# A change to a kernel

A Trainium2 kernel in Tile for eight cores. Each change is traced through the code before it is run; then its result is given, and at the end why.

## The inputs

From the reference program:

~~~python
kernel_name = 'mk_macaron_d1_jaxref_r8_d4d0e9'
~~~

The reference program's inputs, by name, type and shape, before any split over the cores:

~~~text
L0_attn_hidden_states: bfloat16 [2, 1024, 128]
L0_attn_mu_x: bfloat16 [128]
L0_attn_W_x1: bfloat16 [160, 128]
L0_attn_W_x2: bfloat16 [128, 160]
L0_attn_x_bias: bfloat16 [5, 128]
L0_attn_W_r: bfloat16 [64, 128]
L0_attn_W_k: bfloat16 [64, 128]
L0_attn_W_v: bfloat16 [128, 128]
L0_attn_W_g: bfloat16 [128, 128]
L0_attn_A_w: bfloat16 [64, 128]
L0_attn_B_w: bfloat16 [64, 64]
L0_attn_b_w: bfloat16 [64]
L0_attn_bonus: bfloat16 [4, 16]
L0_attn_gn_weight: bfloat16 [128]
L0_attn_gn_bias: bfloat16 [128]
L0_attn_W_o: bfloat16 [128, 128]
L0_ffn_router_w: bfloat16 [8, 128]
L0_ffn_w1: bfloat16 [8, 512, 128]
L0_ffn_b1: bfloat16 [8, 512]
L0_ffn_w2: bfloat16 [8, 128, 512]
L0_ffn_b2: bfloat16 [8, 128]
~~~

## The kernel

This version passes the check below. Parts that the changes do not touch are left out, as marked.

~~~python
import numpy as np
import ml_dtypes
import concourse.bass as bass
from concourse import masks, mybir
BF = mybir.dt.bfloat16
F32 = mybir.dt.float32
ALU = mybir.AluOpType
ACTF = mybir.ActivationFunctionType
PSUM = bass.MemoryType.PSUM
AX = mybir.AxisListType.X
GROUPS = [list(range(8))]
EPS = 1e-5
ONE = 96
def input_shard_spec():
    every = ("core_a", "core_b", "hbm")
    return {
        "L0_attn_hidden_states": ("core_a", ("core_b", "hbm"), None),
        "L0_ffn_w1": (every, None, None),
        "L0_ffn_w2": (every, None, None),
        "L0_ffn_b1": (every, None),
    }
def _constants():
    bf = ml_dtypes.bfloat16
    eye = np.eye(128)
    head = np.arange(128) // 32
    same = (head[:, None] == head[None, :]).astype(np.float64)
    center = eye - same / 32.0
    mean32 = same / 32.0
    vh = np.arange(128) // 64
    hk = (np.arange(128) % 64) // 16
    sel = np.zeros((128, 144))
    sel[np.arange(128), hk * 32 + vh * 16 + 15] = 1.0
    col_h = np.arange(128) // 32
    col_vh = (np.arange(128) % 32) // 16
    bmask = ((hk[:, None] == col_h[None, :]) & (vh[:, None] == col_vh[None, :])).astype(np.float64)
    hsum = (hk[:, None] == col_h[None, :]).astype(np.float64)
    dup = np.zeros((128, 128))
    dup[np.arange(64), np.arange(64)] = 1.0
    dup[np.arange(64), 64 + np.arange(64)] = 1.0
    rest = np.concatenate([center, mean32, bmask, hsum, dup, sel], axis=1)
    prev = np.zeros((8, 8))
    mask = np.zeros((8, 8))
    for r in range(8):
        if r % 4:
            prev[r, r - 1] = 1.0
        for q in range(8):
            mask[r, q] = float(q // 4 == r // 4 and q < r)
    return rest.astype(bf), prev.astype(bf), mask.astype(np.float32)
def kernel(tc, ins, outs):
    nc = tc.nc
    pe, ve, ac, gp, sy = nc.tensor, nc.vector, nc.scalar, nc.gpsimd, nc.sync
    I = {k.replace("L0_", ""): v for k, v in ins.items()}
    rest_np, prev_np, mask_np = _constants()
    rest_d = nc.inline_tensor(rest_np, name="c_rest")
    prev_d = nc.inline_tensor(prev_np, name="c_prev")
    mask_d = nc.inline_tensor(mask_np, name="c_mask")
    pid = sy.partition_id()
    from contextlib import ExitStack
    es = ExitStack()
    with es:
        cp = es.enter_context(tc.tile_pool(name="const", bufs=1))
        wk = es.enter_context(tc.tile_pool(name="work", bufs=2))
        pp = es.enter_context(tc.tile_pool(name="psum", bufs=1, space=PSUM))
        def sb(shape, dt, name):
            return cp.tile(shape, dt, name=name)
        def ps(name, shape, dt, tag, bufs):
            return pp.tile(shape, dt, name=name, tag=tag, bufs=bufs)
        def psA(name, shape=(128, 512), dt=F32):
            return ps(name, list(shape), dt, "A", 3)
        def psB(name, shape=(128, 512), dt=F32):
            return ps(name, list(shape), dt, "B", 2)
        def psC(name, shape=(128, 512), dt=F32):
            return ps(name, list(shape), dt, "C", 2)
        def psD(name, shape=(128, 256), dt=F32):
            return ps(name, list(shape), dt, "D", 1)
        xin = I["attn_hidden_states"]
        x0 = sb([128, 2, 128], BF, "x0")
# ... lines 78 to 89 left out
        gp.memset(b2n[:], 0.0)
        sy.dma_start(out=w1n[:], in_=I["ffn_w1"][0].rearrange("(p q) c -> p q c", q=4))
        sy.dma_start(out=w2n[:], in_=I["ffn_w2"][0])
        sy.dma_start(out=b1c[:], in_=I["ffn_b1"][0:1, :].rearrange("o (p q) -> (o p) q", q=4))
        sy.dma_start(out=x0[:].rearrange("p j c -> p (j c)"), in_=xin[0, :, :].rearrange("(p j) c -> p (j c)", j=2))
        sy.dma_start(out=rw[:], in_=I["ffn_router_w"][:, :])
        ac.preload_act_table_set("natural_log_exp_and_others")
        rest = sb([128, 784], BF, "rest")
        center = rest[:, 0:128]
        mean32 = rest[:, 128:256]
        bmask = rest[:, 256:384]
        hsum = rest[:, 384:512]
        dup = rest[0:64, 512:640]
        def sel(j):
            return rest[:, 640 + 15 - j:640 + 15 - j + 128]
        wx1a = sb([128, 128], BF, "wx1a")
        wx1b = sb([32, 128], BF, "wx1b")
        wx2 = sb([128, 160], BF, "wx2")
        wr = sb([64, 128], BF, "wr")
        wkk = sb([64, 128], BF, "wkk")
        wv = sb([128, 128], BF, "wv")
        wg = sb([128, 128], BF, "wg")
        aw = sb([64, 128], BF, "aw")
        bw = sb([64, 64], BF, "bw")
        wo = sb([128, 128], BF, "wo")
        vrow = sb([8, 128], BF, "vrow")
        brow = sb([2, 64], BF, "brow")
        prevsel = sb([8, 1], BF, "prevsel")
        rmask = sb([128, 8], F32, "rmask")
        sy.dma_start(out=vrow[0:1, :], in_=I["attn_mu_x"][:].unsqueeze(0))
        sy.dma_start(out=rest[:], in_=rest_d[:, :])
        sy.dma_start(out=wv[:], in_=I["attn_W_v"][:, :])
        sy.dma_start(out=vrow[1:6, :], in_=I["attn_x_bias"][:, :])
        sy.dma_start(out=wr[:], in_=I["attn_W_r"][:, :])
        sy.dma_start(out=wkk[:], in_=I["attn_W_k"][:, :])
        sy.dma_start(out=wg[:], in_=I["attn_W_g"][:, :])
        sy.dma_start(out=aw[:], in_=I["attn_A_w"][:, :])
        sy.dma_start(out=bw[:], in_=I["attn_B_w"][:, :])
        sy.dma_start(out=b2n[0:8, :], in_=I["ffn_b2"][:, :])
        sy.dma_start(out=brow[0:1, :], in_=I["attn_b_w"][:].unsqueeze(0))
        sy.dma_start(out=brow[1:2, :], in_=I["attn_bonus"][:, :].rearrange("h k -> (h k)").unsqueeze(0))
        sy.dma_start(out=vrow[6:7, :], in_=I["attn_gn_weight"][:].unsqueeze(0))
        sy.dma_start(out=vrow[7:8, :], in_=I["attn_gn_bias"][:].unsqueeze(0))
        sy.dma_start(out=wo[:], in_=I["attn_W_o"][:, :])
        sy.dma_start(out=prevsel[:], in_=prev_d[bass.ds(pid, 1), :].rearrange("o r -> r o"))
        sy.dma_start(out=rmask[:], in_=mask_d[bass.ds(pid, 1), :].broadcast_to([128, 8]))
        epst = sb([128, 1], F32, "epst")
        ve.memset(epst[:], EPS)
        ones64 = sb([128, 64], F32, "ones64")
        suf = sb([128, 4, 64], F32, "suf")
        pre = sb([128, 4, 64], F32, "pre")
        sstf = sb([128, 1058], BF, "sst")
        sst = sstf[:, 0:1056].rearrange("p (j b) -> p j b", b=66)
        pb = sb([128, 65], F32, "pb")
        dp = sb([128, 16], F32, "dp")
        xna = sb([128, 2, 128], BF, "xna")
        xnc = sb([128, 2, 128], BF, "xnc")
        o128 = sb([128, 128], BF, "o128")
        epsrow = [sb([128, 130], BF, f"epsrow{q}") for q in range(2)]
        halo_all = sb([8, 128], F32, "halo_all")
        recv = sb([128, 8, 16], F32, "recv")
        recvd = sb([128, 8], F32, "recvd")
        def warm(n, cols=512):
            pw_ = psD("p_warm", (128, 512))
            for _ in range(n):
                pe.matmul(pw_[:, 0:cols], dmy[:, 0:128], dmy[:, 0:cols], start=True, stop=True)
        def warmb(n, cols=256):
            if n:
                pw_ = psB("p_warmb")
                for _ in range(n):
                    pe.matmul(pw_[:, 0:cols], dmy[:, 0:128], dmy[:, 0:cols], start=True, stop=True)
        def w1t(e, fc):
            return wall[:, fc, e, 0:128]
        def w2t(e, fc):
            return wall[:, fc, e, 128:256]
        ET = mybir.EngineType
        every = sb([128, 8, 256], BF, "every")
        cc = es.enter_context(tc.collective(
            replica_groups=GROUPS, sems=13, shared_outs=[wall[:], halo_all[:], recvd[:], recv[:], every[:]]))
        def spread(k, dst, src, repeat="R p f -> S p R f"):
            inc = cc.remote_dma_broadcast_einops(dst, src, remote_sem=cc.sems[k], repeat=repeat)
            cc.wait_inc(cc.sems[k], inc, acquire=[dst])
        with tc.manual_schedule(engines={ET.PE, ET.Activation, ET.DVE, ET.Pool}):
            class FFN:
                def __init__(self, src, srct, tagn, g1):
                    self.src, self.srct, self.t, self.g1 = src, srct, tagn, g1
                    self.ht = {}
                    self.xt = {}
                    self.pr = {}
                    self.xs = None
                    self.banks = {}
                def scale(self, xn):
                    self.xn = xn
                    for j in range(2):
                        ve.tensor_scalar(xn[:, j, :], self.src[:, j * 128:(j + 1) * 128], self.mv[:, j, 0:1],
                                         self.rs[:, j:j + 1], op0=ALU.subtract, op1=ALU.mult)
                    ve.memset(xn[:, :, ONE:ONE + 1], 1.0)
                def logits(self):
                    t = self.t
                    pl = psC("p_l" + t)
                    for j in range(2):
                        pe.matmul(pl[:, j * 8:(j + 1) * 8], self.srct[:, j * 128:(j + 1) * 128], rwt[:], start=True, stop=True)
                    self.lg = pl[:, 0:16].rearrange("p (j e) -> p j e", j=2)
                def top(self, between=None):
                    t, lg = self.t, self.lg
                    self.m8 = m8 = wk.tile([128, 2, 8], F32, name="m8" + t)
                    self.ex = ex = wk.tile([128, 2, 8], F32, name="ex" + t)
                    self.sel2 = sel2 = wk.tile([128, 2, 8], F32, name="sel2" + t)
                    self.selp = selp = wk.tile([128, 2, 8], F32, name="selp" + t)
                    for j in range(2):
                        ve.max(m8[:, j, :], lg[:, j, :])
                    ve.tensor_tensor(ex[:], lg, m8[:, :, 0:1].broadcast_to([128, 2, 8]), ALU.subtract)
                    if between:
                        between()
                def top2(self):
                    lg, m8, sel2, selp = self.lg, self.m8, self.sel2, self.selp
                    ve.tensor_tensor(sel2[:], lg, m8[:, :, 1:2].broadcast_to([128, 2, 8]), ALU.is_ge)
                    ve.tensor_scalar(selp[:], sel2[:], 1e-9, None, op0=ALU.max)
                def exps(self):
                    for j in range(2):
                        ac.activation(self.ex[:, j], self.ex[:, j], ACTF.Exp, scale=self.rs[:, j:j + 1])
                def gates(self, scaled=False):
                    t, ex = self.t, self.ex
                    exp_ = wk.tile([128, 2, 8], F32, name="exp" + t)
                    exs = wk.tile([128, 2, 8], F32, name="exs" + t)
                    dn = wk.tile([128, 2], F32, name="dn" + t)
                    ve.tensor_tensor(exp_[:], ex[:], self.selp[:], ALU.mult)
                    ve.tensor_tensor(exs[:], ex[:], self.sel2[:], ALU.mult)
                    ve.tensor_reduce(dn[:].unsqueeze(2), exp_[:], AX, ALU.add)
                    ve.reciprocal(dn[:], dn[:])
                    self.exs = exs
                    self.g2 = g2 = wk.tile([128, 2, 8, 2], BF, name="g2" + t)
                    dr = dn
                    if scaled:
                        dr = wk.tile([128, 2], F32, name="dr" + t)
                        ve.tensor_tensor(dr[:], dn[:], self.rs[:], ALU.mult)
                    self.dr = dr
                    ve.tensor_tensor(g2[:], exs[:].unsqueeze(3).broadcast_to([128, 2, 8, 2]),
                                     dr[:].unsqueeze(2).unsqueeze(3).broadcast_to([128, 2, 8, 2]), ALU.mult)
                    gp.tensor_tensor(self.g1[:, :, 0:8], exs[:], dn[:].unsqueeze(2).broadcast_to([128, 2, 8]), ALU.mult)
                def gatest(self):
                    pg = self.pt3[:, 4:6]
                    for j in range(2):
                        pe.transpose(pg[:, j], self.g1[:, j, :], eye)
                    self.gt = wk.tile([128, 2, 128], BF, name="gt" + self.t)
                    ac.copy(self.gt[:], pg)
                def plain(self):
                    pt = psB("p_xp" + self.t, (128, 2, 128), BF)
                    for j in range(2):
                        pe.transpose(pt[:, j, :], self.xn[:, j, :], eye)
                    self.pt = pt
                def plain_copy(self):
                    self.xp = wk.tile([128, 256], BF, name="xp" + self.t)
                    ve.tensor_copy(self.xp[:], self.pt[:].rearrange("c j t -> c (j t)"))
                def gated(self):
                    self.xg = wk.tile([128, 2, 2, 128], BF, name="xg" + self.t)
                    for j in range(2):
                        ve.tensor_tensor(
                            self.xg[:, :, j].rearrange("p e (a d) -> p e a d", d=2),
                            self.xn[:, j, :].rearrange("p (a d) -> p a d", d=2).unsqueeze(1).broadcast_to([128, 2, 64, 2]),
                            self.g2[:, j, 6:8].unsqueeze(2).broadcast_to([128, 2, 64, 2]), ALU.mult)
                def gated_t(self):
                    self.pt3 = psC("p_xg" + self.t, (128, 6, 128), BF)
                    for j in range(2):
                        for e in range(2):
                            pe.transpose(self.pt3[:, e * 2 + j], self.xg[:, e, j, :], eye)
                def gated_copy(self):
                    xt = wk.tile([128, 2, 256], BF, name="xgt" + self.t)
                    ve.tensor_copy(xt[:].rearrange("p e (j t) -> p (e j) t", j=2), self.pt3[:, 0:4])
                    for e in range(2):
                        self.xt[6 + e] = xt[:, e, :]
                def h_mm(self, step, bank, cols=slice(0, 256)):
                    kind, fc, m = step
                    for q in range(2):
                        e = 2 * m + q
                        x = self.xp if kind == "P" else self.xt[e]
                        pe.matmul(bank[q][:, q * 256 + cols.start:q * 256 + cols.stop], w1t(e, fc), x[:, cols], start=True,
                                  stop=True)
                def h_bank(self, on_dve, other=psA):
                    p = psA("p_h" + self.t)
                    return (p, other("p_hs" + self.t) if on_dve == 2 else p)
                def h(self, k, step, on_dve):
                    h = wk.tile([128, 512], BF, name="h" + self.t, bufs=6)
# ... lines 273 to 305 left out
                def h_by_tokens(self, k, step, js=(0, 1)):
                    h = wk.tile([128, 512], BF, name="h" + self.t, bufs=6)
                    kind, fc, m = step
                    for j, ps in zip(js, (psA("p_h" + self.t), psB("p_hs" + self.t))):
                        for q in range(2):
                            e = 2 * m + q
                            x = self.xp if kind == "P" else self.xt[e]
                            pe.matmul(ps[:, q * 128:(q + 1) * 128], w1t(e, fc), x[:, j * 128:(j + 1) * 128], start=True, stop=True)
                        ac.activation(h[:].rearrange("p (q j t) -> p j q t", q=2, j=2)[:, j],
                                      ps[:, 0:256].rearrange("p (q t) -> p q t", q=2), ACTF.Relu)
                    self.ht[k] = h
                def acc_mm(self, j, w, rhs, last=False):
                    start = j not in self.accs
                    if start:
                        self.accs[j] = self.new_accs[j]()
                    pe.matmul(self.accs[j][:, 0:128], w, rhs, start=start, stop=last)
                def y_half(self, k, step, j, last=False):
                    kind, fc, m = step
                    for q in range(2):
                        w = self.ht[k][:, q * 256 + j * 128:q * 256 + (j + 1) * 128]
                        self.acc_mm(j, w, w2t(2 * m + q, fc), last and q == 1)
                def gate_add(self, m, gf, js=(0, 1)):
                    g0 = 0 if gf.shape[2] == 2 else 2 * m
                    for q in range(2):
                        xs = wk.tile([128, 256], F32, name=f"xq{q}" + self.t)
                        for j in js:
                            c = slice(j * 128, j * 128 + 128)
                            ve.scalar_tensor_tensor(xs[:, c], self.ys[m][:, q * 256 + j * 128:q * 256 + (j + 1) * 128],
                                                    gf[:, j, g0 + q:g0 + q + 1], self.xs[:, c], ALU.mult, ALU.add)
                        self.xs = xs
# ... lines 336 to 356 left out
                def first(self, order, on_dve):
                    for k in range(2):
                        self.banks[k] = self.h_bank(on_dve[k], psB)
                    for j in range(2):
                        for k in range(2):
                            self.h_mm(order[k], self.banks[k], slice(j * 128, j * 128 + 128))
                def run(self, order, on_dve, lag, before, after, y_first=(), stop=None):
                    self.started = False
                    for k in range(stop or len(order) + lag):
# ... lines 366 to 376 left out
                def gate_plain(self, m):
                    self.pr[m] = pr = wk.tile([128, 2, 2, 128], BF, name="pr" + self.t)
                    for j in range(2):
                        ve.tensor_tensor(pr[:, j].rearrange("p e (a d) -> p e a d", d=2),
                                         self.ys[m][:].rearrange("p (e j a d) -> p j e a d", e=2, j=2, d=2)[:, j],
                                         self.g2[:, j, 2 * m:2 * m + 2].unsqueeze(2).broadcast_to([128, 2, 64, 2]), ALU.mult)
                def pair_sum(self, m, en):
                    self.s_ = wk.tile([128, 256], BF, name="prs" + self.t, bufs=3)
                    pr = self.pr.pop(m)
                    en.tensor_tensor(self.s_[:].rearrange("p (j c) -> p j c", j=2), pr[:, :, 0], pr[:, :, 1], ALU.add)
                def total(self, en, res=None):
                    if res is None and self.xs is None:
                        self.xs = self.s_
                        return
                    xs = wk.tile([128, 256], F32 if res is not None else BF, name="xs" + self.t)
                    en.tensor_tensor(xs[:], self.s_[:], (self.xs or res)[:], ALU.add)
                    self.xs = xs
                def bias2(self):
                    for j in range(2):
                        pe.matmul(self.acc[:, j * 128:(j + 1) * 128], self.gt[:, j, :], b2n[:], start=False, stop=False)
            vec = sb([128, 10], F32, "vec")
            mu_x, gw, gbias, b_w, bonus = vec[:, 0:1], vec[:, 6:7], vec[:, 7:8], vec[:, 8:9], vec[:, 9:10]
            mux = sb([128, 1], F32, "mux")
            omux = sb([128, 1], F32, "omux")
# ... lines 401 to 417 left out
            def prep_early(part):
                if part == 0:
                    p = pre_ps[0] = psD("p_mux", (128, 512))
                    pe.matmul(p[:, 0:1], vrow[0:1, :], eye[0:1, 0:1], start=True, stop=True)
                    pe.matmul(p[:, 128:256], wx1a[:], eye, start=True, stop=True)
                    pe.matmul(p[:, 256:288], wx1b[:], eye[0:32, 0:32], start=True, stop=True)
                    return
                p = pre_ps[1] = psC("p_wx2")
                pe.matmul(p[:, 256:384], wv[:], center, start=True, stop=True)
                pe.matmul(p[:, 0:128], wx2[:, 0:128], eye, start=True, stop=True)
                pe.matmul(p[0:32, 128:256], wx2[:, 128:160], eye, start=True, stop=True)
            def prep_early_copy(part):
                p = pre_ps[1 - part]
                if part == 0:
                    ac.copy(wvct[:], p[:, 256:384])
                    ac.copy(x2a[:], p[:, 0:128])
                    ac.copy(x2z[0:32, 4], p[0:32, 128:256])
                    for n in range(4):
                        r = slice(n * 32, n * 32 + 32)
                        gp.tensor_copy(x2z[r, n], x2a[r, :])
                    wv4 = wvct[:].rearrange("c (h u j) -> c u j h", h=4, u=2)
                    for u in range(2):
                        gp.tensor_copy(wvr[:, :, u], wv4[:, u].unsqueeze(3).broadcast_to([128, 16, 4, 16]))
                    return
                ac.copy(mux[:], p[:, 0:1])
                ac.activation(omux[:], p[:, 0:1], ACTF.Copy, scale=-1.0, bias=1.0)
                ac.mul(wx1mt[:, 0:160], p[:, 128:288], mux[:])
                ac.mul(wx1at[:, 0:160], p[:, 128:288], omux[:])
            def prep_mid():
                p = psA("p_w3")
                pe.matmul(p[:, 0:128], wr[:], dup, start=True, stop=True)
                pe.matmul(p[:, 128:256], wkk[:], dup, start=True, stop=True)
                pe.matmul(p[:, 256:384], wg[:], eye, start=True, stop=True)
                return p
            def prep_late():
                p = psD("p_w4", (128, 512))
                pe.matmul(p[:, 384:448], aw[:], eye[0:64, 0:64], start=True, stop=True)
                pe.matmul(p[:, 448:456], vrow[:], eye[0:8, 0:8], start=True, stop=True)
                for h2 in range(2):
                    pe.matmul(p[h2 * 64:(h2 + 1) * 64, 456:458], brow[:], eye[0:2, 0:2], start=True, stop=True)
                pe.matmul(p[0:64, 0:128], bw[:], dup, start=True, stop=True)
                pe.matmul(p[:, 128:384], wo[:], ec[:], start=True, stop=True)
                return p
            x0f = x0[:].rearrange("p j c -> p (j c)")
            x0t = sb([128, 256], F32, "x0t")
# ... lines 463 to 469 left out
            gp.dma_start(out=wx2[:], in_=I["attn_W_x2"][:, :])
            gp.memset(o128[:], 1.0 / 128)
            eps_hi = float(ml_dtypes.bfloat16(EPS))
            gp.memset(epsrow[0][:], eps_hi)
            gp.memset(epsrow[1][:], EPS - eps_hi)
            gp.memset(ones64[:], 1.0)
            for q in range(2):
                gp.memset(g1p[q][:], 0.0)
            gp.memset(suf[:, 3, :], 1.0)
            gp.memset(pre[:, 0, :], 1.0)
            gp.memset(sstf[:, 0:1], 0.0)
            gp.memset(pb[:, 0:1], 1.0)
            gp.memset(dp[:, 8:16], 1.0)
            warm(4)
            warm(3, 256)
            ve.tensor_scalar(ctr, eye, -1.0 / 128, None, op0=ALU.add)
            for q in (slice(0, 1), slice(1, 4)):
                n = q.stop - q.start
                ve.tensor_tensor(w1d[:, q], w1n[:, q], w1n[:, q, ONE:ONE + 1].broadcast_to([128, n, 128]), ALU.subtract)
                ve.tensor_copy(w1d[:, q, ONE:ONE + 1], b1c[:, q].unsqueeze(2))
            w2q = w2n[:].rearrange("c (p q) -> c q p", q=4)
            parts = (slice(0, 1), slice(1, 4))
            pwa = [psA("p_wa0", (128, 1, 128), BF), psA("p_wa1", (128, 3, 128), BF)]
            pwb = [psB("p_wb0", (128, 1, 128), BF), psB("p_wb1", (128, 3, 128), BF)]
            st1 = wk.tile([128, 2, 6], F32, name="sta")
            f1.mv = wk.tile([128, 2, 2], F32, name="mva")
            f1.rs = wk.tile([128, 2], F32, name="rsa")
            def wst_mm(part):
                for n, fc in enumerate(range(4)[parts[part]]):
                    pe.transpose(pwa[part][:, n, :], w1d[:, fc, :], eye)
                for n, fc in enumerate(range(4)[parts[part]]):
                    pe.transpose(pwb[part][:, n, :], w2q[:, fc], eye)
            wst_mm(0)
            ve.tensor_copy(wst[:, 0, 0, :], pwa[0][:, 0])
            ac.mul(wst[:, 0, 1, :], pwb[0][:, 0], 0.5)
            ptx = psC("p_x0t", (128, 256), BF)
            for j in range(2):
                pe.transpose(ptx[:, j * 128:(j + 1) * 128], x0[:, j, :], eye)
            ac.copy(x0t[:], ptx[:])
            prw = psC("p_rw", (128, 8), BF)
            pe.transpose(prw[:], rw[:], eye[0:8, 0:8])
            ac.copy(rwp[:], prw[:])
            for j in range(2):
                ve.bn_stats(st1[:, j, :], x0[:, j, :])
# ... lines 514 to 517 left out
            pe.matmul(prw[:, 0:8], ctr, rwp[:], start=True, stop=True)
            ac.copy(rwt[:], prw[:, 0:8])
            ac.activation(f1.rs[:], f1.mv[:, :, 1], ACTF.Ln, bias=epst[:])
            ac.activation(f1.rs[:], f1.rs[:], ACTF.Exp, scale=-0.5)
            ve.tensor_copy(wst[:, 1:4, 0, :], pwa[1][:])
            ve.tensor_scalar(wst[:, 1:4, 1, :], pwb[1][:], 0.5, None, op0=ALU.mult)
            for fc in range(4):
                spread(fc, wall[:, fc], wst[:, fc].rearrange("p a f -> p (a f)"))
# ... lines 526 to 546 left out
            order = ([("P", fc, m) for fc in range(2) for m in range(3)] + [("P", fc, m) for m in range(3) for fc in (2, 3)]
                     + [("G", fc, 3) for fc in range(4)])
            def zeros():
                gp.memset(cf[64:128], 0.0)
                gp.memset(d4z[:], 0.0)
            def half_b2():
                gp.tensor_scalar(b2n[:], b2n[:], 0.5, None, op0=ALU.mult)
            def gated1():
                f1.gated_t()
                f1.gated_copy()
            gf1 = sb([128, 2, 6], F32, "gf1")
            gp.tensor_tensor(gf1[:], f1.exs[:, :, 0:6], f1.dr[:].unsqueeze(2).broadcast_to([128, 2, 6]), ALU.mult)
            f1.xs = x0f
            relu1 = [0, 0, 0, 0, 1, 0, 1, 0, 1, 0, 0, 0, 0, 0, 0]
            f1.run(order, relu1, 2,
                   {2: [f1.gated], 5: [gated1], 8: [f1.gatest]},
                   {2: [lambda: prep_early_copy(0)], 6: [lambda: prep_early_copy(1), half_b2],
                    9: [lambda: f1.gate_add(0, gf1, (1, 0)), zeros], 11: [lambda: f1.gate_add(1, gf1, (1, 0))]},
                   (3,), stop=12)
            x1 = sb([128, 256], F32, "x1")
            x1c = sb([128, 2, 128], F32, "x1c")
            x1h = [sb([128, 2, 128], BF, f"x1h{q}") for q in range(2)]
            st = wk.tile([128, 2, 6], F32, name="stb")
            mv = wk.tile([128, 2, 2], F32, name="mvb")
            rs = wk.tile([128, 2], F32, name="rsb")
            def x1_half(j):
                q = slice(j * 128, (j + 1) * 128)
                ve.tensor_tensor(x1[:, q], f1.accs[j][:, 0:128], f1.xs[:, q], ALU.add)
                if j:
                    spread(4, halo_all[:], x1[127:128, 128:256], "R p f -> S (R p) f")
            f1.tail(order, relu1, gf1, (1, 0), x1_half)
            for j in (1, 0):
                ve.bn_stats(st[:, j, :], x1[:, j * 128:(j + 1) * 128])
            for j in (1, 0):
                ve.bn_aggr(mv[:, j, :], st[:, j, :])
            pw3 = prep_mid()
            pw4 = prep_late()
            ac.copy(w3t[:, 0:384], pw3[:, 0:384])
            ac.activation(rs[:], mv[:, :, 1], ACTF.Ln, bias=epst[:])
            ac.copy(vec[:], pw4[:, 448:458])
            ac.activation(rs[:], rs[:], ACTF.Exp, scale=-0.5)
            ac.copy(awt[:, 0:64], pw4[:, 384:448])
            ac.preload_act_table_set("exp_and_others")
            xa = sb([128, 2, 128], BF, "xa")
            warmb(9)
            hst = sb([8, 6], F32, "hst")
            hmv = sb([8, 2], F32, "hmv")
            hrs = sb([8, 1], F32, "hrs")
            hal = sb([128, 1], BF, "hal")
            ve.bn_stats(hst[:], halo_all[:])
            ve.bn_aggr(hmv[:], hst[:])
            hve = sb([8, 1], F32, "hve")
            ve.tensor_scalar(hve[:], hmv[:, 1:2], EPS, None, op0=ALU.add)
            gp.tensor_tensor(hrs[:], hve[:], mhalf[:], ALU.pow)
            gp.tensor_tensor(psr[0:8], prevsel[:], hrs[:], ALU.mult)
            ve.tensor_scalar(halc[0:8], halo_all[:], hmv[:, 0:1], None, op0=ALU.subtract)
            for j in (1, 0):
                ve.tensor_scalar(xa[:, j, :], x1[:, j * 128:(j + 1) * 128], mv[:, j, 0:1], rs[:, j:j + 1],
                                 op0=ALU.subtract, op1=ALU.mult)
            pt = [psC(f"p_xat{j}", (128, 128), BF) for j in range(2)]
            for j in (1, 0):
# ... lines 608 to 612 left out
            for j in range(2):
                gp.tensor_scalar(x1c[:, j], x1[:, j * 128:(j + 1) * 128], mv[:, j, 0:1], None, op0=ALU.subtract)
            gp.tensor_copy(x1h[0][:], x1c[:])
            gp.tensor_tensor(x1h[1][:], x1c[:], x1h[0][:], ALU.subtract)
            phl = psB("p_halo")
            pe.matmul(phl[:, 0:1], halc[:], psr[:], start=True, stop=True)
            dt_ = sb([128, 256], BF, "dt")
            ve.tensor_copy(hal[:], phl[:, 0:1])
            ve.tensor_copy(wo2[:], pw4[:, 128:384])
            ve.tensor_tensor(dt_[:, 64:256], xat[:, 0:192], xat[:, 64:256], ALU.subtract)
            ve.tensor_tensor(dt_[:, 1:64], xat[:, 192:255], xat[:, 1:64], ALU.subtract)
            ve.tensor_tensor(dt_[:, 0:1], hal[:], xat[:, 0:1], ALU.subtract)
            pz = psA("p_z0")
            pz1 = psA("p_z1")
# ... lines 627 to 637 left out
            def mu_mm(n, tile_):
                pms[n] = tile_
                pe.matmul(tile_[:, 0:256], x2z[:, n], (zt0 if n < 4 else zt1)[:], start=True, stop=True)
            def m_dve(n):
                ve.scalar_tensor_tensor(ms[n][:], pms[n][:, 0:256], vec[:, 1 + n:2 + n], dt_[:], ALU.add, ALU.mult)
            xv = sb([128, 256], BF, "xv")
            vct = sb([128, 256], BF, "vct")
# ... lines 645 to 654 left out
            def vr_mm(jj, tile_):
                pvr[jj] = tile_
                for q in range(2):
                    pe.matmul(tile_[:, q * 256:(q + 1) * 256], wvr[:, jj * 2 + q].rearrange("c u h k -> c (u h k)"), xv[:],
                              start=True, stop=True)
            def vr_ev(jj, copy):
                copy(vr[:, jj * 2:jj * 2 + 2, :], pvr[jj][:].rearrange("p (j t) -> p j t", j=2))
            d01 = pre[:, 2, :]
            d23 = suf[:, 1, :]
            d12 = sb([128, 64], F32, "d12")
            d4 = sb([128, 64], F32, "d4")
            k4 = sb([128, 4, 64], BF, "k4")
            q4 = sb([128, 4, 64], BF, "q4")
            qc = sb([128, 4, 64], BF, "qc")
            k4f = k4[:].rearrange("p i b -> p (i b)")
            cu = sb([64, 256], BF, "cu")
            cq = sb([64, 128], F32, "cq")
            cr = sb([64, 64], F32, "cr")
            qh, kh = qtf[0:64], ktf[0:64]
            qs = sb([128, 16, 4, 64], BF, "qs")
            pay = sb([128, 16], F32, "pay")
            coef = sb([128, 8], F32, "coef")
            e2 = sb([128, 14], F32, "e2")
            e4 = sb([128, 12], F32, "e4")
            def kv_mul(en, lo, n):
                en.tensor_tensor(kv[:, lo:lo + n, :], vr[:, lo:lo + n, :], k4f.unsqueeze(1).broadcast_to([128, n, 256]),
                                 ALU.mult)
            pkv = {}
            def kv_sum(g):
                pkv[g] = psB(f"p_kv{g}", (128, 4, 66))
                for i in range(4):
                    pe.matmul(pkv[g][:, :, 0:64], eye, kv[:, g * 4:g * 4 + 4, i * 64:(i + 1) * 64], start=i == 0, stop=False)
                pe.matmul(pkv[g][:, :, 64:66], dmy[:, 0:128], dmy[:, 0:8], start=False, stop=True)
            def scan(g):
                ve.tensor_tensor_scan(sstf[:, 1 + g * 264:265 + g * 264], d4z[:].rearrange("p j b -> p (j b)"),
                                      pkv[g][:].rearrange("p j b -> p (j b)"), 0.0, ALU.mult, ALU.add)
            def qs_mul(g, en):
                st_ = sst[:, g * 4:g * 4 + 4, 0:64]
                en.tensor_tensor(qs[:, g * 4:g * 4 + 4], q4[:].unsqueeze(1).broadcast_to([128, 4, 4, 64]),
                                 st_.unsqueeze(2).broadcast_to([128, 4, 4, 64]), ALU.mult)
            def qs_out(g, start=False):
                for j in range(g * 4, g * 4 + 4):
                    pe.matmul(oc[:], sel(j), qs[:, j].rearrange("p i b -> p (i b)"), start=start and j == g * 4, stop=False)
            HV = (slice(128, 256), slice(0, 128))
            pw = [psD("p_w1a", (128, 512)), psC("p_w1b")]
            for n, hv in enumerate(HV):
                pe.matmul(pw[n][:, 0:128], awt, xat[:, hv], start=True, stop=False)
            pw2 = [psC("p_w2a"), None]
            mu_mm(1, psB("p_mu1"))
            mu_mm(3, psA("p_mu3"))
# ... lines 705 to 707 left out
            for hv in HV:
                ve.scalar_tensor_tensor(ms[1][:, hv], pms[1][:, hv], vec[:, 2:3], dt_[:, hv], ALU.add, ALU.mult)
            m_dve(3)
            ve.tensor_tensor(xv[:], ms[3][:], xat[:], ALU.add)
            u2 = sb([128, 256], BF, "u2")
            ac.activation(u2[:], pms[2][:, 0:256], ACTF.Identity, bias=vec[:, 3:4])
# ... lines 714 to 740 left out
            for n in range(2):
                vr_ev(n, ac.copy)
            gp.tensor_tensor(d4[:], suf[:, 0, :], dec[:, 0, :], ALU.mult)
            gp.tensor_copy(d4z[:, :, 1:64], d4[:, 1:64].unsqueeze(1).broadcast_to([128, 4, 63]))
            gp.tensor_copy(pre[:, 1, :], dec[:, 0, :])
            gp.tensor_tensor(d01, dec[:, 0, :], dec[:, 1, :], ALU.mult)
            gp.tensor_tensor(pre[:, 3, :], d12[:], dec[:, 0, :], ALU.mult)
            pq = psC("p_q")
            pe.matmul(pq[:, 0:256], wrt, xat[:], start=True, stop=False)
            pe.matmul(pq[:, 0:256], wrt, ms[0][:], start=False, stop=True)
            vr_mm(4, psA("p_vr4"))
            vr_mm(5, psA("p_vr5"))
            ac.copy(qtf, pq[:, 0:256])
            for n in range(2, 6):
                vr_ev(n, ac.copy)
            kv_mul(ve, 0, 4)
            kv_sum(0)
            ve.tensor_copy(ktf, pk[:, 0:256])
            kv_mul(ve, 4, 4)
            gp.tensor_tensor(q4[:], qt[:], pre[:], ALU.mult)
            kv_mul(gp, 8, 2)
            vr_mm(6, psA("p_vr6"))
            vr_mm(7, psA("p_vr7"))
            vr_ev(6, ac.copy)
            vr_ev(7, ac.copy)
            ac.mul(cu[:], pq[0:64, 0:256], bonus[0:64])
            kv_sum(1)
            scan(0)
            ve.tensor_tensor_scan(pb[:, 1:65], d4[:], ones64[:], 1.0, ALU.mult, ALU.mult)
            gp.tensor_tensor(cf[0:64, 256:448], qh[:, 64:256], kh[:, 0:192], ALU.mult)
            spread(5, recvd[:].unsqueeze(2), pb[:, 64:65])
            gp.tensor_tensor(cf[0:64, 0:256], cu[:], kh, ALU.mult)
            kv_mul(ve, 10, 2)
            kv_sum(2)
            pv = psC("p_v")
            pe.matmul(pv[:, 0:256], wvct[:], xv[:], start=True, stop=True)
            ac.copy(vct[:], pv[:, 0:256])
            ac.preload_act_table_set("silu_and_others")
            pg = psC("p_gg")
            pe.matmul(pg[:, 0:256], wgt, xat[:], start=True, stop=False)
            pe.matmul(pg[:, 0:256], wgt, ms[4][:], start=False, stop=True)
            sl = sb([128, 256], BF, "sl")
            sgw = sb([128, 256], BF, "sgw")
            sgb = sb([128, 256], BF, "sgb")
            ac.activation(sl[:], pg[:, 0:256], ACTF.Silu)
            scan(1)
            kv_mul(ve, 12, 4)
            kv_sum(3)
            qs_mul(0, gp)
            scan(2)
            ve.scalar_tensor_tensor(dp[:, 0:8], recvd[:], 1.0, rmask[:], ALU.subtract, ALU.mult)
            qs_mul(1, ve)
            ve.tensor_scalar(dp[:, 0:8], dp[:, 0:8], 1.0, None, op0=ALU.add)
            scan(3)
            pc0 = psA("p_c0")
            pe.matmul(pc0[:, 0:448], hsum, cf[:, 0:448], start=True, stop=True)
            cb = sb([128, 640], BF, "cb")
            ac.copy(cb[:, 0:448], pc0[:, 0:448])
            ac.copy(pay[:], sst[:, :, 64])
            ac.preload_act_table_set("natural_log_exp_and_others")
            spread(6, recv[:], pay[:])
            gp.tensor_tensor(cq[:], qh[:, 128:256], kh[:, 0:128], ALU.mult)
            gp.tensor_tensor(cr[:], qh[:, 192:256], kh[:, 0:64], ALU.mult)
            gp.tensor_tensor(cf[0:64, 448:576], cq[:], decf[0:64, 64:192], ALU.mult)
            gp.tensor_tensor(cf[0:64, 576:640], cr[:], d12[0:64, :], ALU.mult)
            ve.tensor_tensor(e2[:], dp[:, 1:15], dp[:, 2:16], ALU.mult)
            px2t = [psA("p_x2t0"), None]
            px2 = psA("p_x2")
            def seed_x2t(j):
                for q in range(2):
                    pe.matmul(px2t[j][:, 0:128], x1h[q][:, j], eye, start=q == 0, stop=False)
            def seed_eps(p, n):
                for q in range(2):
                    pe.matmul(p[:, 0:n], o128[:], epsrow[q][:, 0:n], start=q == 0, stop=False)
            seed_x2t(0)
            pvar = [psC("p_var0"), None]
            seed_eps(pvar[0], 128)
            pvr2 = [psC("p_vr20"), None]
            seed_eps(pvr2[0], 129)
            oc = psD("p_oc")
            qs_out(1, True)
            px2t[1] = psB("p_x2t1")
            seed_x2t(1)
            qs_out(0)
            pvar[1] = psA("p_var1")
            seed_eps(pvar[1], 128)
            qs_mul(2, ve)
            ve.tensor_tensor(e4[:], e2[:, 0:12], e2[:, 2:14], ALU.mult)
            qs_out(2)
            qs_mul(3, ve)
            ve.tensor_tensor(coef[:], e4[:, 0:8], e4[:, 4:12], ALU.mult)
            pc1 = psB("p_c1")
            pe.matmul(pc1[:, 0:192], hsum, cf[:, 448:640], start=True, stop=True)
            ac.copy(cb[:, 448:640], pc1[:, 0:192])
            ac.activation(sgb[:].rearrange("p (j b i) -> p i j b", i=2, j=2), sl[:].rearrange("p (i j b) -> p i j b", i=2, j=2),
                          ACTF.Copy, scale=gbias)
            ac.mul(sgw[:], sl[:], gw)
            gp.tensor_tensor(qc[:], q4[:], pb[:, 0:64].unsqueeze(1).broadcast_to([128, 4, 64]), ALU.mult)
            qs_out(3)
            pvr2[1] = psB("p_vr21")
            cv = sb([128, 640], BF, "cv")
            ve.tensor_tensor(cv[:, 0:256], cb[:, 0:256], vct[:], ALU.mult)
            ve.tensor_tensor(coef[:], coef[:], rmask[:], ALU.mult)
            ve.tensor_tensor(cv[:, 256:448], cb[:, 256:448], vct[:, 0:192], ALU.mult)
            sc = sb([128, 16, 8], F32, "sc")
            ve.tensor_tensor(sc[:], recv[:].rearrange("p r j -> p j r"), coef[:].unsqueeze(1).broadcast_to([128, 16, 8]),
                             ALU.mult)
            si = sb([128, 16], F32, "si")
            ve.tensor_reduce(si[:].unsqueeze(2), sc[:], AX, ALU.add)
            ve.tensor_tensor(cv[:, 448:576], cb[:, 448:576], vct[:, 0:128], ALU.mult)
            sib = sb([128, 8, 16], BF, "sib")
            ve.tensor_tensor(sib[:], bmask.rearrange("p (a j) -> p a j", j=16), si[:].unsqueeze(1).broadcast_to([128, 8, 16]),
                             ALU.mult)
            gp.tensor_tensor(cv[:, 576:640], cb[:, 576:640], vct[:, 0:64], ALU.mult)
            pe.matmul(oc[:], eye, cv[:, 0:256], start=False, stop=False)
            pe.matmul(oc[:, 64:256], eye, cv[:, 256:448], start=False, stop=False)
            pe.matmul(oc[:, 128:256], eye, cv[:, 448:576], start=False, stop=False)
            pe.matmul(oc[:, 192:256], eye, cv[:, 576:640], start=False, stop=False)
            pe.matmul(oc[:], sib[:].rearrange("p a j -> p (a j)"), qc[:].rearrange("p i b -> p (i b)"), start=False, stop=True)
            sq = sb([128, 2, 128], BF, "sq")
            rg = sb([128, 2, 128], F32, "rg")
            ocg = sb([128, 256], F32, "ocg")
            yt = sb([128, 2, 128], BF, "yt")
            def halves(ap):
                return ap.rearrange("p (i j b) -> p j i b", i=2, j=2)
            for j in range(2):
                ac.activation(sq[:, j].rearrange("p (i b) -> p i b", i=2), halves(oc[:])[:, j], ACTF.Square)
# ... lines 868 to 893 left out
            rs2 = sb([128, 2], F32, "rs2")
            f2 = FFN(None, x2t, "c", g1p[1])
            f2.rs, f2.xn, f2.xp = rs2, xnc, xpc
            ONES = slice(ONE, ONE + 1)
            for j in range(2):
# ... lines 899 to 901 left out
                gp.tensor_copy(xpc[:, q], x2t[:, q])
            ve.tensor_tensor(xnc[:], px2v[:, 1], x1c[:], ALU.add)
            ve.tensor_tensor(x2[:].rearrange("p (j c) -> p j c", j=2), px2v[:, 0], x1[:].rearrange("p (j c) -> p j c", j=2),
                             ALU.add)
            for j in range(2):
                pe.matmul(pvr2[j][:, 0:128], o128[:], sq2[:, j], start=False, stop=False)
# ... lines 908 to 917 left out
            def token_std():
                ac.activation(rs2[:], lnt[:], ACTF.Exp, scale=-0.5)
                ac.activation(xnc[:, :, ONE], lnt[:], ACTF.Exp, scale=0.5)
                f2.exps()
                f2.gates(True)
                gp.tensor_tensor(gf[:], f2.exs[:, :, 4:6], f2.dr[:].unsqueeze(2).broadcast_to([128, 2, 2]), ALU.mult)
            f2.top()
            f2.ys = {}
# ... lines 926 to 928 left out
            def gated2():
                f2.gated_t()
                f2.gated_copy()
# ... lines 932 to 940 left out
            def out_half(j):
                ve.tensor_tensor(yo[:, tok[j]], f2.accs[j][:, 0:128], f2.xs[:, tok[j]], ALU.add)
            f2.tail(order, relu2, gf, (0, 1), out_half)
            rows = [slice(0, 32), slice(32, 80), slice(80, 128)]
# ... lines 945 to 950 left out
~~~

## The check

Each version is built for the chip and then run in the instruction-level simulator with its race detector on. The run must end, and the outputs must be finite and agree with the reference within bounds. A version can fail by a data race, a semaphore race, a deadlock, NaN or inf, wrong values, a read of memory that it has not written, or a refusal by the build. The simulator fills memory that was never written with NaN and refuses most reads of bytes that still belong to an earlier tile. Tile gives a tile its slot at its first write; tiles of one tag take their slots in the order in which the code first writes them, while other ready work may be reordered; a deadlock over slots is found when the kernel is built.

## Change 1, to the kernel above

~~~diff
--- before.py
+++ after.py
@@ -39,22 +39,21 @@
     dup[np.arange(64), 64 + np.arange(64)] = 1.0
     rest = np.concatenate([center, mean32, bmask, hsum, dup, sel], axis=1)
     prev = np.zeros((8, 8))
-    mask = np.zeros((8, 8))
+    follows = (np.arange(8) % 4 != 0).astype(np.float32)[:, None]
     for r in range(8):
         if r % 4:
             prev[r, r - 1] = 1.0
-        for q in range(8):
-            mask[r, q] = float(q // 4 == r // 4 and q < r)
-    return rest.astype(bf), prev.astype(bf), mask.astype(np.float32)
+    return rest.astype(bf), prev.astype(bf), follows
 def kernel(tc, ins, outs):
     nc = tc.nc
     pe, ve, ac, gp, sy = nc.tensor, nc.vector, nc.scalar, nc.gpsimd, nc.sync
     I = {k.replace("L0_", ""): v for k, v in ins.items()}
-    rest_np, prev_np, mask_np = _constants()
+    rest_np, prev_np, follows_np = _constants()
     rest_d = nc.inline_tensor(rest_np, name="c_rest")
     prev_d = nc.inline_tensor(prev_np, name="c_prev")
-    mask_d = nc.inline_tensor(mask_np, name="c_mask")
+    follows_d = nc.inline_tensor(follows_np, name="c_follows")
     pid = sy.partition_id()
+    pid_ve = ve.partition_id()
     from contextlib import ExitStack
     es = ExitStack()
     with es:
@@ -115,7 +114,7 @@
         vrow = sb([8, 128], BF, "vrow")
         brow = sb([2, 64], BF, "brow")
         prevsel = sb([8, 1], BF, "prevsel")
-        rmask = sb([128, 8], F32, "rmask")
+        follows = sb([128, 1], F32, "follows")
         sy.dma_start(out=vrow[0:1, :], in_=I["attn_mu_x"][:].unsqueeze(0))
         sy.dma_start(out=rest[:], in_=rest_d[:, :])
         sy.dma_start(out=wv[:], in_=I["attn_W_v"][:, :])
@@ -132,7 +131,7 @@
         sy.dma_start(out=vrow[7:8, :], in_=I["attn_gn_bias"][:].unsqueeze(0))
         sy.dma_start(out=wo[:], in_=I["attn_W_o"][:, :])
         sy.dma_start(out=prevsel[:], in_=prev_d[bass.ds(pid, 1), :].rearrange("o r -> r o"))
-        sy.dma_start(out=rmask[:], in_=mask_d[bass.ds(pid, 1), :].broadcast_to([128, 8]))
+        sy.dma_start(out=follows[:], in_=follows_d[bass.ds(pid, 1), :].broadcast_to([128, 1]))
         epst = sb([128, 1], F32, "epst")
         ve.memset(epst[:], EPS)
         ones64 = sb([128, 64], F32, "ones64")
@@ -141,7 +140,10 @@
         sstf = sb([128, 1058], BF, "sst")
         sst = sstf[:, 0:1056].rearrange("p (j b) -> p j b", b=66)
         pb = sb([128, 65], F32, "pb")
-        dp = sb([128, 16], F32, "dp")
+        dp = sb([128, 16, 8], F32, "dp")
+        hs = sb([128, 130], F32, "hs")
+        hr = sb([128, 16, 8], F32, "hr")
+        bmaskf = sb([128, 128], BF, "bmaskf")
         xna = sb([128, 2, 128], BF, "xna")
         xnc = sb([128, 2, 128], BF, "xnc")
         o128 = sb([128, 128], BF, "o128")
@@ -479,7 +481,8 @@
             gp.memset(pre[:, 0, :], 1.0)
             gp.memset(sstf[:, 0:1], 0.0)
             gp.memset(pb[:, 0:1], 1.0)
-            gp.memset(dp[:, 8:16], 1.0)
+            gp.memset(dp[:], 0.0)
+            gp.memset(hs[:, 0:1], 0.0)
             warm(4)
             warm(3, 256)
             ve.tensor_scalar(ctr, eye, -1.0 / 128, None, op0=ALU.add)
@@ -581,6 +584,7 @@
                 ve.bn_aggr(mv[:, j, :], st[:, j, :])
             pw3 = prep_mid()
             pw4 = prep_late()
+            ac.mul(bmaskf[:], bmask, follows[:])
             ac.copy(w3t[:, 0:384], pw3[:, 0:384])
             ac.activation(rs[:], mv[:, :, 1], ACTF.Ln, bias=epst[:])
             ac.copy(vec[:], pw4[:, 448:458])
@@ -668,14 +672,11 @@
             qc = sb([128, 4, 64], BF, "qc")
             k4f = k4[:].rearrange("p i b -> p (i b)")
             cu = sb([64, 256], BF, "cu")
-            cq = sb([64, 128], F32, "cq")
-            cr = sb([64, 64], F32, "cr")
+            cq = sb([64, 128], BF, "cq")
+            cr = sb([64, 64], BF, "cr")
             qh, kh = qtf[0:64], ktf[0:64]
             qs = sb([128, 16, 4, 64], BF, "qs")
             pay = sb([128, 16], F32, "pay")
-            coef = sb([128, 8], F32, "coef")
-            e2 = sb([128, 14], F32, "e2")
-            e4 = sb([128, 12], F32, "e4")
             def kv_mul(en, lo, n):
                 en.tensor_tensor(kv[:, lo:lo + n, :], vr[:, lo:lo + n, :], k4f.unsqueeze(1).broadcast_to([128, n, 256]),
                                  ALU.mult)
@@ -756,6 +757,7 @@
             kv_mul(ve, 0, 4)
             kv_sum(0)
             ve.tensor_copy(ktf, pk[:, 0:256])
+            ve.tensor_tensor_scan(pb[:, 1:65], d4[:], ones64[:], 1.0, ALU.mult, ALU.mult)
             kv_mul(ve, 4, 4)
             gp.tensor_tensor(q4[:], qt[:], pre[:], ALU.mult)
             kv_mul(gp, 8, 2)
@@ -763,17 +765,18 @@
             vr_mm(7, psA("p_vr7"))
             vr_ev(6, ac.copy)
             vr_ev(7, ac.copy)
-            ac.mul(cu[:], pq[0:64, 0:256], bonus[0:64])
             kv_sum(1)
             scan(0)
-            ve.tensor_tensor_scan(pb[:, 1:65], d4[:], ones64[:], 1.0, ALU.mult, ALU.mult)
             gp.tensor_tensor(cf[0:64, 256:448], qh[:, 64:256], kh[:, 0:192], ALU.mult)
             spread(5, recvd[:].unsqueeze(2), pb[:, 64:65])
+            kv_mul(ve, 10, 2)
+            ve.tensor_scalar(cu[:], qh, bonus[0:64], None, op0=ALU.mult)
             gp.tensor_tensor(cf[0:64, 0:256], cu[:], kh, ALU.mult)
-            kv_mul(ve, 10, 2)
             kv_sum(2)
             pv = psC("p_v")
             pe.matmul(pv[:, 0:256], wvct[:], xv[:], start=True, stop=True)
+            ac.copy(dp[:].rearrange("p j (g r) -> p j g r", g=2)[:, :, :, 1:4],
+                    recvd[:].rearrange("p (g r) -> p g r", g=2)[:, :, 1:4].unsqueeze(1).broadcast_to([128, 16, 2, 3]))
             ac.copy(vct[:], pv[:, 0:256])
             ac.preload_act_table_set("silu_and_others")
             pg = psC("p_gg")
@@ -788,9 +791,7 @@
             kv_sum(3)
             qs_mul(0, gp)
             scan(2)
-            ve.scalar_tensor_tensor(dp[:, 0:8], recvd[:], 1.0, rmask[:], ALU.subtract, ALU.mult)
             qs_mul(1, ve)
-            ve.tensor_scalar(dp[:, 0:8], dp[:, 0:8], 1.0, None, op0=ALU.add)
             scan(3)
             pc0 = psA("p_c0")
             pe.matmul(pc0[:, 0:448], hsum, cf[:, 0:448], start=True, stop=True)
@@ -799,11 +800,10 @@
             ac.copy(pay[:], sst[:, :, 64])
             ac.preload_act_table_set("natural_log_exp_and_others")
             spread(6, recv[:], pay[:])
-            gp.tensor_tensor(cq[:], qh[:, 128:256], kh[:, 0:128], ALU.mult)
-            gp.tensor_tensor(cr[:], qh[:, 192:256], kh[:, 0:64], ALU.mult)
             gp.tensor_tensor(cf[0:64, 448:576], cq[:], decf[0:64, 64:192], ALU.mult)
             gp.tensor_tensor(cf[0:64, 576:640], cr[:], d12[0:64, :], ALU.mult)
-            ve.tensor_tensor(e2[:], dp[:, 1:15], dp[:, 2:16], ALU.mult)
+            ve.tensor_tensor(cq[:], qh[:, 128:256], kh[:, 0:128], ALU.mult)
+            ve.tensor_tensor(cr[:], qh[:, 192:256], kh[:, 0:64], ALU.mult)
             px2t = [psA("p_x2t0"), None]
             px2 = psA("p_x2")
             def seed_x2t(j):
@@ -825,10 +825,8 @@
             pvar[1] = psA("p_var1")
             seed_eps(pvar[1], 128)
             qs_mul(2, ve)
-            ve.tensor_tensor(e4[:], e2[:, 0:12], e2[:, 2:14], ALU.mult)
             qs_out(2)
             qs_mul(3, ve)
-            ve.tensor_tensor(coef[:], e4[:, 0:8], e4[:, 4:12], ALU.mult)
             pc1 = psB("p_c1")
             pe.matmul(pc1[:, 0:192], hsum, cf[:, 448:640], start=True, stop=True)
             ac.copy(cb[:, 448:640], pc1[:, 0:192])
@@ -840,17 +838,14 @@
             pvr2[1] = psB("p_vr21")
             cv = sb([128, 640], BF, "cv")
             ve.tensor_tensor(cv[:, 0:256], cb[:, 0:256], vct[:], ALU.mult)
-            ve.tensor_tensor(coef[:], coef[:], rmask[:], ALU.mult)
             ve.tensor_tensor(cv[:, 256:448], cb[:, 256:448], vct[:, 0:192], ALU.mult)
-            sc = sb([128, 16, 8], F32, "sc")
-            ve.tensor_tensor(sc[:], recv[:].rearrange("p r j -> p j r"), coef[:].unsqueeze(1).broadcast_to([128, 16, 8]),
-                             ALU.mult)
-            si = sb([128, 16], F32, "si")
-            ve.tensor_reduce(si[:].unsqueeze(2), sc[:], AX, ALU.add)
+            ve.tensor_copy(hr[:], recv[:].rearrange("p r j -> p j r"))
             ve.tensor_tensor(cv[:, 448:576], cb[:, 448:576], vct[:, 0:128], ALU.mult)
+            ve.tensor_tensor_scan(hs[:, 1:129], dp[:].rearrange("p j r -> p (j r)"), hr[:].rearrange("p j r -> p (j r)"), 0.0,
+                                  ALU.mult, ALU.add)
             sib = sb([128, 8, 16], BF, "sib")
-            ve.tensor_tensor(sib[:], bmask.rearrange("p (a j) -> p a j", j=16), si[:].unsqueeze(1).broadcast_to([128, 8, 16]),
-                             ALU.mult)
+            ve.tensor_tensor(sib[:], bmaskf[:].rearrange("p (a j) -> p a j", j=16),
+                             hs[:, 0:128].rearrange("p (j r) -> p r j", r=8)[:, bass.ds(pid_ve, 1), :].broadcast_to([128, 8, 16]), ALU.mult)
             gp.tensor_tensor(cv[:, 576:640], cb[:, 576:640], vct[:, 0:64], ALU.mult)
             pe.matmul(oc[:], eye, cv[:, 0:256], start=False, stop=False)
             pe.matmul(oc[:, 64:256], eye, cv[:, 256:448], start=False, stop=False)
~~~

### Trace

1. The diff, hunk by hunk.
- `_constants`: the 8x8 `mask` becomes `follows`, shape (8,1), 0 for ranks 0 and 4 and 1 otherwise.
- `kernel` head: `follows_d` replaces `mask_d`; `pid_ve = ve.partition_id()` is new.
- `rmask` [128,8] becomes `follows` [128,1], and its load changes with it.
- `dp` grows to [128,16,8]; `hs` [128,130], `hr` [128,16,8] and `bmaskf` [128,128] are new.
- Memsets: all of `dp` to 0 and `hs[:, 0:1]` to 0.
- `ac.mul(bmaskf[:], bmask, follows[:])` after `prep_late`.
- `cq`, `cr` become BF; `coef`, `e2`, `e4` go.
- The `pb` scan moves up on DVE, in front of `kv_mul(ve, 4, 4)`.
- `cu` moves from ScalarE (reading `pq`) to DVE (reading `qh`), after `kv_mul(ve, 10, 2)`.
- An `ac.copy` from `recvd` into `dp` is added before the `vct` copy.
- Two DVE instructions on the old `dp` are removed.
- The products `cq` and `cr` move from Pool to DVE and to a place below the two `cf` products.
- The `e2`, `e4`, `coef` instructions are removed.
- `sc`/`si` become a copy into `hr`, a scan into `hs`, and `sib` from `bmaskf` and a slice of `hs` chosen by `pid_ve`.

2. Do the removed names survive anywhere printed? `rmask` was read by the old `dp` line and by `coef`, both removed. `e2`, `e4`, `coef`, `sc`, `si` have no printed reader left. Nothing dangles in the printed lines.

3. Is the load of `follows` well formed? `follows_d[bass.ds(pid, 1), :]` is [1,1] and is broadcast to [128,1]; a source may repeat, by the Trainium skill's page on DMA. It has the same form as the load of `rmask`. The reader `ac.mul(bmaskf[:], bmask, follows[:])` comes later in the code, and ScalarE takes a [128,1] per-partition scale. `bmask` is a slice of `rest`, loaded before it. Closed.

4. Is the `pb` scan early enough and still fed? It reads `d4`, written by `gp.tensor_tensor(d4[:], suf[:, 0, :], dec[:, 0, :], ALU.mult)` above it, and `ones64`, set at the start. It writes `pb[:, 1:65]`; `spread(5, recvd[:].unsqueeze(2), pb[:, 64:65])` stays below. The order write, then send, holds.

5. Does `cu` on DVE read written data? `qh` is `qtf[0:64]`; `ac.copy(qtf, pq[:, 0:256])` stands above the move. The reader `gp.tensor_tensor(cf[0:64, 0:256], cu[:], kh, ALU.mult)` comes directly after the new `cu` line, so writer precedes reader. `bonus[0:64]` is a slice of `vec`, an F32 pointer scalar on the same partitions. Legal, and the bf16 rounding of `qtf` is a small change.

6. Could the new `ac.copy` from `recvd` block ScalarE in a ring? It follows `spread(5, ...)`, whose `cc.wait_inc(..., acquire=[dst])` covers `recvd`. Each core sends `pb` after DVE work that stands earlier in the code, namely the scan after `ktf`. No core needs ScalarE work below this copy in order to send, so every core reaches its send. No cycle shows.

7. Are the shapes of that copy equal? `dp` as `p j g r` with r in 1:4 gives [128,16,2,3]. `recvd` as [128,2,4] sliced 1:4, with a unit dim broadcast to 16, gives [128,16,2,3]. Columns r=0 and r=4 of each j keep the zero from `gp.memset(dp[:], 0.0)`, which comes earlier.

8. Does the scan compute the old sums? With k = 8j+r, `hs[k+1] = dp[k]*hs[k] + hr[k]`, starting from 0.0. `hs[:, 8j+pid]` is the state before rank `pid`.
- Rank 2: state = dp[1]*hr[0] + hr[1], the old sum with coefficient recvd[1] for rank 0 and 1 for rank 1.
- Rank 7: it holds ranks 4, 5, 6, since dp at r=4 is 0.
- Rank 0, j=0: it reads `hs[:, 0]`, which is memset; for j>0 it reads the state after rank 7 of the previous j, and rank 4 reads the state after rank 3. Both are multiplied by `bmaskf`, which is 0 there because `follows` is 0.
The slice `hs[:, 0:128]` stays inside the columns 0..128 that are written. The recurrence is right.

9. Is `sib` legal? `hs[:, 0:128]` as `p r j`, indexed at `bass.ds(pid_ve, 1)`, is [128,1,16], broadcast to [128,8,16]; the innermost step is 8 fp32. Both inputs start at partition 0, so the quadrant hang in the Trainium skill's VectorE page does not arise. `pid_ve` belongs to the engine that uses it.

10. Now the moved products. After the change the code reads:
- `gp.tensor_tensor(cf[0:64, 448:576], cq[:], decf[0:64, 64:192], ALU.mult)`
- `gp.tensor_tensor(cf[0:64, 576:640], cr[:], d12[0:64, :], ALU.mult)`
- `ve.tensor_tensor(cq[:], qh[:, 128:256], kh[:, 0:128], ALU.mult)`
- `ve.tensor_tensor(cr[:], qh[:, 192:256], kh[:, 0:64], ALU.mult)`
Who writes `cq` before the first line? Its only earlier mention is the allocation `cq = sb([64, 128], BF, "cq")`. The old Pool lines that wrote it stood above and are removed. `zeros()` clears `cf[64:128]` and `d4z`, not `cq`. The same holds for `cr`.

11. Could the scheduler place the DVE products first? Dependencies are recorded in code order: at the Pool read no write exists, so no read-after-write edge arises. The later DVE write becomes a write after a read and, if ordered, is held behind the Pool read. Pool and DVE also lie within `tc.manual_schedule`, so neither engine is left free to reorder. Could left-out lines write `cq`? All the gaps between its allocation and this use (705 to 707, 714 to 740) stand before the old writers, which overwrote the whole tile, so an extra writer there would be pointless.

12. What follows from the read? `cq` and `cr` are const-pool tiles, used once, and a tile gets its slot at its first write, so at the Pool read the tile has no written bytes at all. The first product therefore takes 64x128 unwritten elements. If it ran on, NaN would pass through `cf[0:64, 448:640]`, `pc1`, `cb`, `cv` and `oc`. The read itself is met before the NaN spreads.

13. Space: `hs` is 520 bytes, `hr` 512, `dp` grows by 448, `bmaskf` is 256 per partition, less the removed tiles. Growth is small, so no sum is needed.

14. Weighing. The recurrence, the mask and the broadcast hold on the printed lines. The products reading `cq` and `cr` before any write are wrong on every schedule, since code order fixes them. The forecast is a failure by reading memory never written; a NaN (E) or a refusal at build (H) are the other forms the same fault could take.

Verdict before the run: it reads memory that it has not written, or goes out of bounds (chance of passing: 3 in 100).

### Result

The version read memory that it had not written, or went out of bounds.

~~~text
concourse.bass_interp.WorkerFailure: Worker process crashed during simulation: 2 (exit code 1), 3 (exit code 1), 4 (exit code 1), 6 (exit code 1), 8 (exit code 1)
Worker 2 raised RuntimeError: Attempt to read data for sbuf tensor cq_653 (id: 147) accessed memory that's uninitialized
(The other workers' errors are in this exception's `raised`, and on stderr.)
~~~

## Trying a fix

Step 10 found this fault. Worker 2's message names `cq_653` (id: 147), the tile that Pool reads before DVE writes it; `cr` has the same slip. A repair must put both DVE products ahead of both Pool reads, keeping the products on DVE.

~~~diff
--- before.py
+++ after.py
@@ -801,8 +801,8 @@
             ac.preload_act_table_set("natural_log_exp_and_others")
             spread(6, recv[:], pay[:])
+            ve.tensor_tensor(cq[:], qh[:, 128:256], kh[:, 0:128], ALU.mult)
+            ve.tensor_tensor(cr[:], qh[:, 192:256], kh[:, 0:64], ALU.mult)
             gp.tensor_tensor(cf[0:64, 448:576], cq[:], decf[0:64, 64:192], ALU.mult)
             gp.tensor_tensor(cf[0:64, 576:640], cr[:], d12[0:64, :], ALU.mult)
-            ve.tensor_tensor(cq[:], qh[:, 128:256], kh[:, 0:128], ALU.mult)
-            ve.tensor_tensor(cr[:], qh[:, 192:256], kh[:, 0:64], ALU.mult)
             px2t = [psA("p_x2t0"), None]
             px2 = psA("p_x2")
~~~

Each Pool product now follows, in code order, the DVE product that fills its whole operand, so Tile records the read after the write. The DVE pair needs only `qtf` and `ktf`, both written earlier, so no ring forms, and no tile is added. The first fault could still hide one in the code it stopped short of: the new scan into `hs`, the slice of `hs` at `pid_ve`, or the bf16 rounding. The recurrence and its bounds hold on paper, so a pass is likely. Chance of passing: 88 in 100.

The patched version passed the check.

The run confirms that the inverted order was the fault and that no second one stops the check. The message names only `cq`, and the patch swaps both pairs at once, so the share of `cr` is read from the code. Each DVE product has to stand only above its own Pool read, not above both. The patched version was not run on a chip. The swap cures it: the only order added is the true write before read, and both products stay on DVE, so no part of the change is given up. The two DVE lines could also stand higher, anywhere below the write of `ktf`.

## Why change 1 failed

Tile finds what a read depends on in the accesses to the tile that it has recorded so far, so a read is ordered only behind writes that stand above it in the code. The change left no write of `cq` or `cr` above the Pool reads. Before the change, Pool wrote both tiles in the two lines directly above the reads.

A chip would be harmed as well: it would multiply whatever bytes lie there, and the result goes through `pc1`, `cb` and `cv` into `oc` (not run on a chip).

The trace in hindsight. Step 10 decided it, and step 11 rightly held that no scheduling could repair the order.

The patched version keeps the lines that steps 3 to 9 examined and passes the check, which agrees with those steps. Step 11 argued about lines 705 to 707 and 714 to 740 without seeing them; the message agrees that nothing there wrote the whole of `cq`.

To carry over. When a producer is moved, to another engine or only to another place, check that it still stands in the code above every reader that needs its value, since Tile takes dependencies from code order.
